# A change to a kernel

A Trainium2 kernel in raw Bass. Each change is traced through the code before it is run; then its result is given, and at the end why.

## The inputs

From the reference program:

~~~python
kernel_name = 'mk_adj_preln_d2_adj_r2_c30c23'
~~~

The reference program's inputs, by name, type and shape:

~~~text
x: float32 [8, 1024, 128]
adj: float32 [1024, 1024]
L0_gnn_W: float32 [128, 128]
L0_gnn_b_lin: float32 [128]
L0_gnn_b: float32 [128]
L1_gnn_Wc: float32 [128, 128]
L1_gnn_bc: float32 [128]
L1_gnn_g1: float32 [128]
L1_gnn_be1: float32 [128]
L1_gnn_Wq: float32 [128, 128]
L1_gnn_Wk: float32 [128, 128]
L1_gnn_Wv: float32 [128, 128]
L1_gnn_Wo: float32 [128, 128]
L1_gnn_bo: float32 [128]
L1_gnn_g2: float32 [128]
L1_gnn_be2: float32 [128]
L1_gnn_W1: float32 [128, 256]
L1_gnn_b1: float32 [256]
L1_gnn_W2: float32 [256, 128]
L1_gnn_b2: float32 [128]
L1_gnn_g3: float32 [128]
L1_gnn_be3: float32 [128]
~~~

## The kernel

This version passes the check below. Parts that the changes do not touch are left out, as marked.

~~~python
from contextlib import ExitStack
import concourse.bass as bass
from concourse import mybir
F32 = mybir.dt.float32
BF16 = mybir.dt.bfloat16
FP8 = mybir.dt.float8e4
ALU = mybir.AluOpType
ACT = mybir.ActivationFunctionType
AX = mybir.AxisListType
P = 128
B, N, D, H = 8, 1024, 128, 4
T = N // P
HALF = N // 2
HT = T // 2
HD = D // H
HID = 2 * D
HC = HID // P
EPS = 1e-5
FAR = 2.0 ** 100
# ... lines 20 to 27 stand in the diff
            if not (last and s in prep) and not (first and s in post)]
def bc(ap, n):
    return ap.rearrange("p (k o) -> p k o", o=1).to_broadcast([ap.shape[0], ap.shape[1], n])
def build(nc, x, adj, W, b_lin, b, Wc, bcv, g1, be1, Wq, Wk, Wv, Wo, bo, g2, be2, W1, b1, W2, b2, g3, be3, out):
    x1_dram = nc.dram_tensor("after_block1", (B, N, D), F32, kind="Internal").ap()
    with ExitStack() as ctx:
        sb = lambda n, s, d: ctx.enter_context(nc.sbuf_tensor(n, s, d))
        banks = ctx.enter_context(nc.psum_tensor("banks", [P, 8, HALF], F32))
        shared = {
            "ident": sb("ident", [P, P], F32),
            "neg_half": sb("neg_half", [P, T], F32),
            "adjT": sb("adjT", [P, T, N], FP8),
            "off": sb("off", [P, T, N], BF16),
            "two_over_lam": sb("two_over_lam", [P, 1], F32),
        }
        block1(nc, x, adj, W, b_lin, b, x1_dram, banks, shared)
        block2(nc, x1_dram, Wc, bcv, g1, be1, Wq, Wk, Wv, Wo, bo, g2, be2, W1, b1, W2, b2, g3, be3, out, banks, shared)
def arrivals(bt, par):
    return (bt // 2 + 1 if isinstance(bt, int) else (bt - par) // 2 + 1) * 16
# ... lines 47 to 50 left out
def block1(nc, x, adj, W, b_lin, b, x1_dram, banks, shared):
    with ExitStack() as ctx:
# ... lines 53 to 65 left out
        xin = sb("xin", [P, 2, T, D], F32)
# ... lines 67 to 78 left out
        stats = sb("stats", [P, T, 6], F32)
# ... lines 80 to 99 left out
        x_in = [sem(f"x_in{k}") for k in range(2)]
# ... lines 101 to 112 left out
        h0_done = sem("h0_done")
# ... lines 114 to 121 left out
        tlo_ready = sem("tlo_ready")
        thi_ready = sem("thi_ready")
        ptlo_done = sem("ptlo_done")
        pthi_done = sem("pthi_done")
        av_done = sem("av_done")
        oT_done = sem("oT_done")
        rden_done = sem("rden_done")
        y_done = sem("y_done")
        tot_done = sem("tot_done")
        v_step = sem("v_step")
        v_ready = sem("v_ready")
        fin_step = sem("fin_step")
        lam_done = sem("lam_done")
        held_pool = sem("held_pool")
        held_dve = sem("held_dve")
        held_sp = sem("held_sp")
# ... lines 138 to 145 stand in the diff
            return {u: [s for s in AUX1[u] if s in order] for u in AUX1}, order
        def base(bt):
            if isinstance(bt, int):
                return 6 if bt == 0 else 4 + PER * bt
            return bt * PER + 4
        def batches(eng, body):
            body(0, 0, 0)
            with eng.Fori(0, (B - 2) // 2) as i:
                for k in (1, 2):
                    body(i * 2 + k, k % 2, None)
            body(B - 1, (B - 1) % 2, B - 1)
        block = ctx.enter_context(nc.Block())
        @block.sync
        def _(sp):
            def hold(s, value):
                sp.wait_ge(s, value)
                sp.sem_inc(held_sp, 1)
            sp.sem_inc(x1_out, 16)
            sp.dma_start(xin[:, 0], rows(x[0])).then_inc(x_in[0], 16)
            for t in range(T):
                sp.dma_start(adj_f[:, t, :], adj[P * t:P * (t + 1), :]).then_inc(adj_in[t], 16)
            sp.dma_start(w_sb[:, :], W).then_inc(consts_in, 16)
            sp.dma_start(blin_col[:, :], b_lin.rearrange("(d o) -> d o", o=1)).then_inc(consts_in, 16)
            sp.dma_start(b_row[:, :], across(b)).then_inc(consts_in, 16)
            sp.dma_start(xin[:, 1], rows(x[1])).then_inc(x_in[1], 16)
            def body(bt, par, bk):
                if bk != 0:
                    pieces, order = lists(bk)
                    hold(aux_free, base(bt) + order.index("ot1") + 1)
                    sp.dma_start(rows(x1_dram[bt - 1] if isinstance(bt, int) else
# ... lines 176 to 181 stand in the diff
            with sp.Fori(0, (B - 2) // 2) as i:
                for k in (1, 2):
                    load(i * 2 + k, k % 2)
                    body(i * 2 + k, k % 2, None)
            body(B - 1, (B - 1) % 2, B - 1)
            _, order = lists(B - 1)
            sp.wait_ge(aux_free, base(B - 1) + len(order) + 2)
            sp.dma_start(rows(x1_dram[B - 1]), xn[:, :, :]).then_inc(x1_out, 16)
            sp.wait_ge(x1_out, 16 * (B + 1))
        @block.gpsimd
        def _(pool):
            for m in (ident, identb, far_diag):
                nc.gpsimd.memset(m[:, :], 0.0).then_inc(zeroed, 1)
            nc.gpsimd.memset(ones[:, :], 1.0).then_inc(zeroed, 1)
            nc.gpsimd.memset(neg_half[:, :], -0.5).then_inc(zeroed, 1)
            nc.gpsimd.memset(v[:, :], 1.0 / N).then_inc(zeroed, 1)
# ... lines 198 to 201 left out
            def hold(s, value):
                pool.wait_ge(s, value)
                pool.sem_inc(held_pool, 1)
            def split_v(n, m):
                if m is not None:
                    hold(v_step, n)
                nc.gpsimd.tensor_scalar(vp[:, :, 0], v[:, :], 1.0, 0.0, ALU.mult, ALU.add).then_inc(v_step, 1)
                hold(v_step, n + 1)
                nc.gpsimd.tensor_tensor(vr1[:, :], v[:, :], vp[:, :, 0], ALU.subtract).then_inc(v_step, 1)
                hold(v_step, n + 2)
                nc.gpsimd.tensor_scalar(vp[:, :, 1], vr1[:, :], 1.0, 0.0, ALU.mult, ALU.add).then_inc(v_step, 1)
                hold(v_step, n + 3)
                nc.gpsimd.tensor_tensor(vp[:, :, 2], vr1[:, :], vp[:, :, 1], ALU.subtract).then_inc(v_step, 1)
                hold(v_step, n + 4)
                pool.sem_inc(v_ready, 1)
            def ln_scale(n):
                hold(mv_done, n * 1 + 1)
                nc.gpsimd.tensor_scalar(ve[:, :], mv[:, :, 1], 1.0, EPS, ALU.mult, ALU.add).then_inc(ve_done, 1)
# ... lines 220 to 226 stand in the diff
            split_v(0, None)
# ... lines 228 to 235 stand in the diff
                if bk is None or bk > 1:
                    hold(aux_free, base(bt))
# ... lines 238 to 249 stand in the diff
                                nc.gpsimd.tensor_tensor(vsum[:, :], v[:, :], y[:, :], ALU.add).then_inc(v_step, 1)
                        if s == "norm":
# ... lines 252 to 258 stand in the diff
            act.sem_inc(oT_done, 1)
            for j in range(T):
# ... lines 261 to 269 stand in the diff
            def prep(s, value, par):
                if s in ("h0T0", "h0T1"):
                    k = int(s[-1])
                    act.wait_ge(aux_ready, value)
                    nc.scalar.activation(h0T[:, HALF * k:HALF * (k + 1)], aux, ACT.Copy).then_inc(aux_free, 1)
                if s in ("hT0", "hT1"):
                    k = int(s[-1])
                    act.wait_ge(aux_ready, value)
                    nc.scalar.activation(hT[:, par, HALF * k:HALF * (k + 1)], aux, ACT.Identity, bias=blin_col[:, 0:1])\
                        .then_inc(aux_free, 1)
                if s in ("hrow0", "hrow1"):
                    k = int(s[-1])
                    act.wait_ge(aux_ready, value)
                    nc.scalar.activation(hrow[:, par, HT * k:HT * (k + 1), :].rearrange("p t d -> p (t d)"), aux, ACT.Copy)\
# ... lines 284 to 290 stand in the diff
                act.wait_ge(max_done, U + 1)
                if not isinstance(U, int) or U >= 2:
                    act.wait_ge(thi_ready, U - 1)
                nc.scalar.activation(prob[:, u % 2, :], scores[u % 2], ACT.Exp, bias=nmax[:, u:u + 1],
                                     accum_out=den[:, par, u:u + 1]).then_inc(exp_done, 1)
            def evac_hi(ub, u):
                U = ub * T + u
                act.wait_ge(thi_ready, U + 1)
                g = u // GROUP
                if u % GROUP == 0 and (not isinstance(U, int) or U >= 2 * GROUP):
                    act.wait_ge(av_done, ub * 2 + g - 1)
                c = P * (u % GROUP)
                nc.scalar.activation(pt[:, g, HT:T, c:c + P],
                                     banks[:, BANK_T + 1, :].rearrange("p (t n) -> p t n", t=HT), ACT.Copy)\
                    .then_inc(pthi_done, 1)
            def copy_out(g, half, value):
                act.wait_ge(av_done, g + 1)
                if value is not None:
                    act.wait_ge(aux_ready, value)
                nc.scalar.activation(oT[:, HALF * half:HALF * (half + 1)], obank, ACT.Copy).then_inc(oT_done, 1)
# ... lines 311 to 319 stand in the diff
                    if bk != 0 or u >= 2:
                        evac_hi(bt if u >= 2 else bt - 1, (u - 2) % T)
                    if u == 1 and bk != 0:
                        copy_out(bt * 2 - 2, 0, base(bt))
                    if u == 5 and bk != 0:
# ... lines 325 to 330 stand in the diff
                evac_hi(B - 1, u)
            _, order = lists(B - 1)
            copy_out(2 * B - 2, 0, base(B - 1) + len(order))
            copy_out(2 * B - 1, 1, None)
        @block.vector
        def _(dve):
            def hold(s, value):
                dve.wait_ge(s, value)
                dve.sem_inc(held_dve, 1)
# ... lines 340 to 357 stand in the diff
            dve.wait_ge(sym_ready, T)
            for j in range(T):
                nc.vector.tensor_scalar(off[:, j, :], off[:, j, :], -1.0, 1.0, ALU.mult, ALU.add).then_inc(off_ready, 1)
            dve.wait_ge(off_ready, T)
            def mask_unit(U, u):
                dve.wait_ge(s_ready, U + 1)
                if not isinstance(U, int) or U >= 2:
                    hold(masked, U - 1)
                nc.vector.scalar_tensor_tensor(out=z[:, u % 2, :], in0=scores[u % 2], scalar=0.0, in1=off[:, u, :],
                                               op0=ALU.is_equal, op1=ALU.max).then_inc(z_done, 1)
            def max_unit(U, u):
                hold(masked, U + 1)
                if not isinstance(U, int) or U >= T:
                    hold(exp_done, U - T + 1)
                nc.vector.tensor_reduce(nmax[:, u:u + 1], scores[u % 2], AX.X, ALU.max, negate=True).then_inc(max_done, 1)
            def evac_lo(ub, u):
                U = ub * T + u
                hold(tlo_ready, U + 1)
                g = u // GROUP
                if u % GROUP == 0 and (not isinstance(U, int) or U >= 2 * GROUP):
                    dve.wait_ge(av_done, ub * 2 + g - 1)
                c = P * (u % GROUP)
# ... lines 380 to 394 stand in the diff
                    nc.vector.tensor_reduce(tot[:, :], aux[:, 0:T], AX.X, ALU.add).then_inc(fin_step, 1)
                    hold(fin_step, bt * 2 + 1)
                    dve.sem_inc(aux_free, 1)
                    nc.vector.tensor_scalar(tot2[:, :], tot[:, :], TINY, None, ALU.max).then_inc(fin_step, 1)
                    hold(fin_step, bt * 2 + 2)
                    nc.vector.reciprocal(rtot[:, :], tot2[:, :]).then_inc(tot_done, 1)
            def output(s, value, n, par):
                k = int(s[-1])
                if k == 0:
                    hold(exp_done, (n + 1) * T)
                    nc.vector.reciprocal(rden[:, :], den[:, par, :]).then_inc(rden_done, 1)
                    hold(rden_done, n * 1 + 1)
                    if not isinstance(n, int) or n > 0:
                        hold(x1_out, n * 16 + 16)
                hold(aux_ready, value)
                hold(xb_done, n * 1 + 1)
                for q in range(HT):
                    t = HT * k + q
                    ins = nc.vector.scalar_tensor_tensor(out=xn[:, t, :], in0=aux[:, P * q:P * (q + 1)], scalar=rden[:, t:t + 1],
                                                         in1=xb[:, par, t, :], op0=ALU.mult, op1=ALU.add)
                ins.then_inc(aux_free, 1)
# ... lines 416 to 433 stand in the diff
            for u in (T - 2, T - 1):
                evac_lo(B - 1, u)
            for k in range(2):
                output(f"ot{k}", end + k + 1, B - 1, (B - 1) % 2)
            dve.wait_ge(aux_ready, end + 3)
            nc.vector.tensor_reduce(y[:, :], aux[:, 0:3 * T].rearrange("p (t k) -> p t k", k=3), AX.X, ALU.add)\
                .then_inc(aux_free, 1)
            dve.wait_ge(aux_free, end + 3)
            nc.vector.tensor_tensor_reduce(junk[:, :], v[:, :], y[:, :], 1.0, 0.0, ALU.mult, ALU.add, nd[:, 0:1])\
                .then_inc(fin_step, 1)
            nc.vector.tensor_tensor_reduce(junk2[:, :], v[:, :], v[:, :], 1.0, 0.0, ALU.mult, ALU.add, nd[:, 1:2])\
                .then_inc(fin_step, 1)
            dve.wait_ge(aux_ready, end + 4)
            nc.vector.tensor_copy(fin[:, 0:2], aux[:, 0:2]).then_inc(fin_step, 1)
            n = 2 * B + 3
            for ins in (lambda: nc.vector.tensor_scalar(fin[:, 2:3], fin[:, 1:2], TINY, None, ALU.max),
# ... lines 450 to 458 left out
                nc.vector.tensor_scalar(off[:, j, :], off[:, j, :], -FAR, None, ALU.mult).then_inc(off_ready, 1)
            dve.wait_ge(off_ready, 2 * T)
        @block.tensor
        def _(pe):
            pe.wait_ge(idents, 3)
            for j in range(T):
                if j == 0:
                    pe.wait_ge(adj_bf, T)
                if j >= 4:
                    pe.wait_ge(adjT_copied, j - 3)
                for i in range(T):
                    ins = nc.tensor.transpose(banks[:, j % 4, :].bitcast(BF16)[:, P * i:P * (i + 1)],
                                              off[:, i, P * j:P * (j + 1)], identb[:, :])
                ins.then_inc(adjT_ready, 1)
            def prep(s, value, par, n):
                k = int(s[-1])
# ... lines 475 to 481 stand in the diff
                if s in ("hT0", "hT1"):
                    ins = nc.tensor.matmul(aux, w_sb[:, :], h0T[:, HALF * k:HALF * (k + 1)], start=True, stop=True)
                if s in ("hrow0", "hrow1"):
                    for q in range(HT):
                        t = HT * k + q
                        ins = nc.tensor.transpose(aux[:, P * q:P * (q + 1)], hT[:, par, P * t:P * (t + 1)], ident[:, :])
                ins.then_inc(aux_ready, 1)
            def power(s, value, n):
                pe.wait_ge(aux_free, value - 1)
                pe.wait_ge(v_ready, n) if s != "norm" else pe.wait_ge(v_step, n)
                if s == "norm":
                    nc.tensor.matmul(aux[:, 0:T], ones[:, :], vsum[:, :], start=True, stop=True).then_inc(aux_ready, 1)
                    return
                for j in range(T):
                    for i in range(T):
                        ins = nc.tensor.matmul(aux[:, 3 * j:3 * j + 3], sym[:, i, P * j:P * (j + 1)], vp[:, i, :],
                                               start=(i == 0), stop=(i == T - 1))
                ins.then_inc(aux_ready, 1)
# ... lines 500 to 512 left out
            def lower_unit(U, u):
                pe.wait_ge(z_done, U + 1)
                for k in range(2):
                    ins = nc.tensor.matmul(scores[u % 2][:, HALF * k:HALF * (k + 1)], far_diag[:, :],
                                           z[:, u % 2, HALF * k:HALF * (k + 1)], start=False, stop=True, skip_group_check=True)
                ins.then_inc(masked, 1)
            def transpose_unit(U, u):
                pe.wait_ge(exp_done, U + 1)
                for half, (free, ready) in enumerate(((ptlo_done, tlo_ready), (pthi_done, thi_ready))):
                    if not isinstance(U, int) or U >= 1:
                        pe.wait_ge(free, U * 1)
                    for q in range(HT):
                        t = HT * half + q
                        ins = nc.tensor.transpose(banks[:, BANK_T + half, P * q:P * (q + 1)],
                                                  prob[:, u % 2, P * t:P * (t + 1)], ident[:, :])
                    ins.then_inc(ready, 1)
            def values_chunk(g, gpar, par, c):
                if c == 0:
                    pe.wait_ge(ptlo_done, (g + 1) * GROUP)
                    pe.wait_ge(pthi_done, (g + 1) * GROUP)
                    pe.wait_ge(oT_done, g + 1)
                for j in (2 * c, 2 * c + 1):
                    ins = nc.tensor.matmul(obank, hrow[:, par, j, :], pt[:, gpar, j, :], start=(j == 0), stop=(j == T - 1))
                if c == 3:
# ... lines 537 to 543 stand in the diff
                ins.then_inc(aux_ready, 1)
            def body(bt, par, bk):
                pieces, order = lists(bk)
                U0 = bt * T
                for u in range(T):
                    if u == 0:
                        pe.wait_ge(aux_free, base(bt))
                    scores_unit(U0 + u, u, par)
                    if bk != 0 or u >= 2:
                        transpose_unit(U0 + u - 2, (u - 2) % T)
                    if u < 2 and bk != 0:
                        values_chunk(bt * 2 - 2, 0, 1 - par, u + 2)
                    if 2 <= u < 6 and bk != 0:
# ... lines 557 to 562 stand in the diff
                            prep(s, value, 1 - par, bt + 1)
# ... lines 564 to 573 stand in the diff
            for u in (T - 2, T - 1):
                transpose_unit((B - 1) * T + u, u)
            for c in (2, 3):
                values_chunk(2 * B - 2, 0, (B - 1) % 2, c)
            for c in range(4):
# ... lines 579 to 596 stand in the diff
BANKED = ("h1t0", "h1t1", "g0", "g1", "ag0", "ag1", "x1t0", "x1t1", "q0", "q1", "k0", "k1", "v0", "v1",
          "or0", "or1", "ot0", "ot1", "wo0", "wo1", "x2t0", "x2t1", "w10", "w11", "w12", "w13", "w20", "w21")
UNITS = T * H
QT = 2
QN = QT * P
QU = QT * H
AV_AT = (10, 12)
COPY_AT = 13
def block2(nc, x1_dram, Wc, bcv, g1, be1, Wq, Wk, Wv, Wo, bo, g2, be2, W1, b1, W2, b2, g3, be3, out, banks, shared):
    SCALE = float(HD) ** -0.5
    parts_dram = nc.dram_tensor("parts_of_q_and_k", (2, 3, D, N), BF16, kind="Internal").ap()
    with ExitStack() as ctx:
        sb = lambda n, s, d: ctx.enter_context(nc.sbuf_tensor(n, s, d))
        sem = lambda n: ctx.enter_context(nc.semaphore(n))
        ident, neg_half, adjT, off, two_over_lam = (shared[k] for k in ("ident", "neg_half", "adjT", "off", "two_over_lam"))
        pt = sb("pt2", [P, 2, T, H, QN], F32)
# ... lines 613 to 617 left out
        x1b = sb("x1b", [P, 2, T, D], F32)
# ... lines 619 to 628 left out
        vecs = {n: sb("v_" + n, [P, D], F32) for n in ("bc", "g1", "be1", "bo", "g2", "be2", "b2", "g3", "be3")}
# ... lines 630 to 634 left out
        for c in ("next", "last"):
            ln[c] = dict(stats=sb("stats_" + c, [P, T, 6], F32), mv=sb("mv_" + c, [P, T, 2], F32),
# ... lines 637 to 641 left out
        x_in = sem("x_in2")
# ... lines 643 to 682 left out
        oT_done = sem("oT_done2")
# ... lines 684 to 689 left out
        auxr = aux.rearrange("p (t d) -> p t d", t=HT)
# ... lines 691 to 701 left out
        PER = len(BANKED)
        PREP = [s for u in sorted(BESIDE) for half in BESIDE[u] for s in half if s not in POST2]
        POST = [s for u in sorted(BESIDE) for half in BESIDE[u] for s in half if s in POST2]
        def beside(bk):
            keep = lambda s: not (bk == 0 and s in POST2) and not (bk == B - 1 and s not in POST2)
            table = {u: [[s for s in half if keep(s)] for half in BESIDE.get(u, ([], []))] for u in range(UNITS)}
            order = [s for u in range(UNITS) for half in table[u] for s in half if s in BANKED]
            return table, order
        def base(bt):
            return PER // 2 if isinstance(bt, int) and bt == 0 else bt * PER
# ... lines 712 to 729 left out
        def _(sp):
            def hold(s, value):
                sp.wait_ge(s, value)
                sp.sem_inc(held_sp, 1)
# ... lines 734 to 740 left out
            for n, src in (("bc", bcv), ("g1", g1), ("be1", be1), ("bo", bo), ("g2", g2), ("be2", be2), ("b2", b2),
                           ("g3", g3), ("be3", be3)):
                sp.dma_start(vecs[n][:, :], across(src)).then_inc(consts_in, 16)
            def step(s, n, par):
                if s == "ln1_stats0":
                    if not isinstance(n, int) or n > 0:
                        hold(x1b_done, n * 1)
                    sp.dma_start(h1x[:, :, :], one(x1_dram, n)).then_inc(x_in, 16)
                if s in ("qstack", "kstack"):
                    k = "qk".index(s[0])
# ... lines 751 to 760 left out
            def post_step(s, n, value):
                if s == "ln3_stats0":
# ... lines 763 to 766 left out
            def body(bt, par, bk):
                table, order = beside(bk)
                for u in range(UNITS):
                    for s in table[u][0] + table[u][1]:
                        step(s, bt + 1, 1 - par) if s not in POST2 else \
                            post_step(s, bt - 1, base(bt) + order.index("w21") + 1)
            batches(sp, body)
            for s in POST:
                post_step(s, B - 1, base(B - 1) + PER)
            sp.wait_ge(out_done, 16 * (B + 1))
        @block.gpsimd
        def _(pool):
            def hold(s, value):
                pool.wait_ge(s, value)
                pool.sem_inc(held_pool, 1)
# ... lines 782 to 796 left out
            def step(s, n, par):
                if s == "ln1_stats1":
# ... lines 799 to 802 left out
                if s == "gsplit":
# ... lines 804 to 807 left out
                if s == "gmid":
# ... lines 809 to 811 left out
                if s == "lng_stats1":
                    scale("next", n, 1)
                if s == "lng_apply1":
                    hold(lng_applied, n * 1 + 1)
                    nc.gpsimd.tensor_tensor(gf, gf, rows_b("g1"), ALU.mult).then_inc(lng_affine, 1)
                    hold(lng_affine, n * 2 + 1)
                    nc.gpsimd.tensor_tensor(gf, gf, rows_b("be1"), ALU.add).then_inc(lng_affine, 1)
                if s == "x1b":
                    hold(x1_done, n * 1 + 1)
                    nc.gpsimd.tensor_tensor(x1b[:, par], h1x[:, :, :], rows_b("bo"), ALU.add).then_inc(x1b_done, 1)
                if s in ("q1", "k1"):
                    k = "qk".index(s[0])
# ... lines 824 to 829 left out
            def post_step(s, n):
                if s == "ln2_stats1":
                    scale("last", n, 0)
                if s == "ln2_apply1":
# ... lines 834 to 837 left out
                if s == "w11":
                    hold(hid_done, n * 4 + 1)
                    nc.gpsimd.tensor_tensor(post[:, :, :], post[:, :, :], rows_b("b2"), ALU.add).then_inc(x2b_done, 1)
                if s == "ln3_stats1":
                    scale("last", n, 1)
                if s == "ln3_apply1":
# ... lines 844 to 860 left out
        def _(act):
            def step(s, n, par, value):
                k = int(s[-1]) if s in BANKED else 0
                cols = slice(HALF * k, HALF * (k + 1))
                tiles = slice(HT * k, HT * (k + 1))
                if s in ("ln1_relu0", "ln1_relu1"):
                    act.wait_ge(nmr_done, n * 1 + 1)
                    L = ln["next"]
                    half = int(s[-1])
                    for t in range(HT * half, HT * (half + 1)):
# ... lines 871 to 873 left out
                if s in ("h1t0", "h1t1", "x1t0", "x1t1"):
                    act.wait_ge(aux_ready, value)
                    nc.scalar.activation(fT[:, cols], aux, ACT.Copy).then_inc(aux_free, 1)
                if s in ("g0", "g1"):
# ... lines 878 to 881 left out
                if s in ("q0", "q1", "k0", "k1"):
                    act.wait_ge(aux_ready, value)
                    nc.scalar.activation(parts[:, 3 * "qk".index(s[0]), cols], aux, ACT.Copy).then_inc(hi_done, 1)
                if s in ("v0", "v1"):
                    act.wait_ge(aux_ready, value)
                    nc.scalar.activation(vrow[:, par, tiles, :], auxr, ACT.Copy).then_inc(aux_free, 1)
            def post_step(s, n, value):
                k = int(s[-1]) if s in BANKED else 0
                if s in ("ot0", "ot1", "x2t0", "x2t1"):
                    act.wait_ge(aux_ready, value)
                    nc.scalar.activation(fT[:, HALF * k:HALF * (k + 1)], aux, ACT.Copy).then_inc(aux_free, 1)
                if s in ("w10", "w11", "w12", "w13"):
# ... lines 894 to 903 left out
                if s == "gelu":
                    act.wait_ge(hid_done, n * 4 + 4)
                    nc.scalar.activation(hidT, hidT, ACT.Gelu).then_inc(gelu_done, 1)
                if s == "res":
# ... lines 908 to 910 left out
            def exp_unit(bt, u, par):
                U = bt * UNITS + u
# ... lines 913 to 917 left out
            def evac_hi(bt, u):
# ... lines 919 to 923 left out
                nc.scalar.activation(pt[:, q % 2, HT:T, h, P * i:P * (i + 1)],
                                     banks[:, BANK_T + 1, :].rearrange("p (t n) -> p t n", t=HT), ACT.Copy)\
                    .then_inc(pthi_done, 1)
            def copy_out(bt, q, value):
# ... lines 928 to 930 left out
                nc.scalar.activation(oT[:, QN * q:QN * (q + 1)], obank, ACT.Copy).then_inc(oT_done, 1)
# ... lines 932 to 936 left out
            def body(bt, par, bk):
                table, order = beside(bk)
                def aside(half, u):
                    for s in table[u][half]:
                        value = base(bt) + order.index(s) + 1 if s in BANKED else None
                        step(s, bt + 1, 1 - par, value) if s not in POST2 else post_step(s, bt - 1, value)
                for u in range(UNITS):
# ... lines 944 to 949 left out
                    if found and not (found[1] and bk == 0):
                        q, ago = found
                        copy_out(bt - ago, q, base(bt) + order.index("or1") + 1 if q == 0 and bk != 0 else None)
# ... lines 953 to 958 left out
            value = base(B - 1) + PER // 2
# ... lines 960 to 963 left out
        def _(dve):
            def hold(s, value):
                dve.wait_ge(s, value)
                dve.sem_inc(held_dve, 1)
            dve.wait_ge(consts_in, 16 * NV)
            def statistics(c, n, k, src, half):
                L = ln[c]
                i = n * 2 + k
                for t in range(HT * half, HT * (half + 1)):
                    ins = nc.vector.bn_stats(L["stats"][:, t, :], src[:, t, :])
                if half == 0:
# ... lines 975 to 979 left out
                for t in range(T):
                    ins = nc.vector.bn_aggr(L["mv"][:, t, :], L["stats"][:, t, :])
                ins.then_inc(L["mv_done"], 1)
            def apply(c, n, k, rows_, half, done):
                L = ln[c]
                dve.wait_ge(L["rstd_done"], n * 2 + k + 1)
                for t in range(HT * half, HT * (half + 1)):
                    ins = nc.vector.tensor_scalar(rows_[:, t, :], rows_[:, t, :], L["nm"][:, t:t + 1], L["rstd"][:, t:t + 1],
                                                  ALU.add, ALU.mult)
                if half == 1:
                    ins.then_inc(done, 1)
            def step(s, n, value):
                k = int(s[-1]) if s[-1] in "01" else 0
                cols = slice(HALF * k, HALF * (k + 1))
                tiles = slice(HT * k, HT * (k + 1))
                if s in ("ln1_stats0", "ln1_stats1"):
                    dve.wait_ge(x_in, n * 16 + 16)
                    statistics("next", n, 0, h1x, k)
                if s == "gsplit":
# ... lines 999 to 1002 left out
                if s == "gmid":
                    dve.wait_ge(grem_done, n * 1 + 1)
                    nc.vector.tensor_copy(parts[:, 1, :], rem).then_inc(gmid_done, 1)
                if s in ("ag0", "ag1"):
# ... lines 1007 to 1011 left out
                if s in ("lng_stats0", "lng_stats1"):
                    dve.wait_ge(aux_free, value)
                    statistics("next", n, 1, gf, k)
                if s in ("lng_apply0", "lng_apply1"):
                    apply("next", n, 1, gf, k, lng_applied)
                if s == "lng_relu":
# ... lines 1018 to 1020 left out
                if s in ("q0", "q1", "k0", "k1"):
                    q = "qk".index(s[0])
# ... lines 1023 to 1028 left out
            def post_step(s, n, value, par):
                k = int(s[-1]) if s[-1] in "01" else 0
                tiles = slice(HT * k, HT * (k + 1))
                if s == "or0":
# ... lines 1033 to 1036 left out
                if s in ("or0", "or1"):
                    dve.wait_ge(aux_ready, value)
                    by_head = lambda a: a.rearrange("p (g d) -> p g d", d=HD)
                    nc.vector.tensor_tensor(by_head(flat(post[:, tiles, :])), by_head(aux),
                                            bc(rden[:, HT * H * k:HT * H * (k + 1)], HD), ALU.mult).then_inc(aux_free, 1)
                if s in ("wo0", "wo1"):
                    dve.wait_ge(aux_ready, value)
                    dve.wait_ge(x1b_done, n * 1 + 1)
                    nc.vector.tensor_tensor(flat(post[:, tiles, :]), aux, flat(x1b[:, par, tiles, :]), ALU.add)\
                        .then_inc(aux_free, 1)
                if s in ("ln2_stats0", "ln2_stats1"):
                    dve.wait_ge(aux_free, value)
                    statistics("last", n, 0, post, k)
                if s in ("ln2_apply0", "ln2_apply1"):
                    apply("last", n, 0, post, k, ln2_applied)
                if s in ("w20", "w21"):
# ... lines 1053 to 1056 left out
                if s in ("ln3_stats0", "ln3_stats1"):
                    dve.wait_ge(aux_free, value)
                    statistics("last", n, 1, post, k)
                if s in ("ln3_apply0", "ln3_apply1"):
                    apply("last", n, 1, post, k, ln3_applied)
            def low_unit(bt, u):
                U = bt * UNITS + u
# ... lines 1064 to 1066 left out
            def evac_lo(bt, u):
# ... lines 1068 to 1072 left out
                nc.vector.tensor_copy(pt[:, q % 2, 0:HT, h, P * i:P * (i + 1)],
                                      banks[:, BANK_T, :].rearrange("p (t n) -> p t n", t=HT)).then_inc(ptlo_done, 1)
# ... lines 1075 to 1081 left out
            def body(bt, par, bk):
                table, order = beside(bk)
                seen = [base(bt)]
                def aside(half, u):
                    for s in table[u][half]:
                        if s in BANKED:
                            seen[0] = base(bt) + order.index(s) + 1
# ... lines 1089 to 1099 left out
            value = base(B - 1) + PER // 2
# ... lines 1101 to 1104 left out
        def _(pe):
            pe.wait_ge(consts_in, 16 * NV)
            def turn(src, k, nodes_in_rows):
                for q in range(HT):
                    t = HT * k + q
# ... lines 1110 to 1112 left out
            def times(w, k):
                for q in range(HT):
                    t = HT * k + q
# ... lines 1116 to 1120 left out
            def convolve(t):
                q = t % HT
# ... lines 1123 to 1127 left out
            def step(s, n, par, value):
                k = int(s[-1]) if s in BANKED else 0
                if s in BANKED and s not in ("ag0", "ag1"):
                    bank_free(value)
                if s in ("ag0a", "ag1a"):
                    bank_free(value + 1)
                    if s == "ag0a":
# ... lines 1135 to 1137 left out
                    for t in (HT * k, HT * k + 1):
                        convolve(t)
                if s in ("ag0", "ag1"):
                    for t in (HT * k + 2, HT * k + 3):
                        ins = convolve(t)
                if s in ("h1t0", "h1t1"):
# ... lines 1144 to 1146 left out
                if s in ("g0", "g1"):
                    ins = times(wts["c"][:, :], k)
                if s in ("x1t0", "x1t1"):
# ... lines 1150 to 1152 left out
                if s in ("q0", "q1", "k0", "k1"):
                    ins = nc.tensor.matmul(aux, wts[s[0]][:, :], fT[:, HALF * k:HALF * (k + 1)], start=True, stop=True)
                if s in ("v0", "v1"):
# ... lines 1156 to 1158 left out
            def post_step(s, n, value):
# ... lines 1160 to 1163 left out
                if s in ("or0", "or1"):
                    if k == 0:
                        pe.wait_ge(oT_done, (n + 1) * (T // QT))
                    ins = turn(oT, k, False)
                if s in ("ot0", "ot1"):
                    ins = turn(post, k, True)
                if s in ("wo0", "wo1"):
                    ins = times(wts["o"][:, :], k)
                if s in ("x2t0", "x2t1"):
# ... lines 1173 to 1175 left out
                if s in ("w10", "w11", "w12", "w13"):
                    c, half = k // 2, k % 2
                    ins = nc.tensor.matmul(aux, w1_sb[:, P * c:P * (c + 1)], fT[:, HALF * half:HALF * (half + 1)],
                                           start=True, stop=True)
                if s in ("w20", "w21"):
                    if k == 0:
                        pe.wait_ge(gelu_done, n * 1 + 1)
                    for q in range(HT):
                        t = HT * k + q
# ... lines 1185 to 1188 left out
            def scores_unit(bt, u, par):
                U = bt * UNITS + u
# ... lines 1191 to 1198 left out
            def transpose_unit(bt, u):
                U = bt * UNITS + u
                pe.wait_ge(exp_done, U + 1)
                for half, (free, ready) in enumerate(((ptlo_done, tlo_ready), (pthi_done, thi_ready))):
                    if not isinstance(U, int) or U >= 1:
                        pe.wait_ge(free, U * 1)
                    for q in range(HT):
                        t = HT * half + q
                        ins = nc.tensor.transpose(banks[:, BANK_T + half, P * q:P * (q + 1)],
                                                  prob[:, u % 2, P * t:P * (t + 1)], ident[:, :])
                    ins.then_inc(ready, 1)
            def values_half(bt, q, par, half):
                g = bt * (T // QT) + q
                if half == 0:
                    pe.wait_ge(ptlo_done, bt * UNITS + (q + 1) * QU)
                    pe.wait_ge(pthi_done, bt * UNITS + (q + 1) * QU)
                    if not isinstance(g, int) or g >= 1:
                        pe.wait_ge(oT_done, g * 1)
                for j in range(HT * half, HT * (half + 1)):
# ... lines 1218 to 1221 left out
                if half == 1:
# ... lines 1223 to 1228 left out
            def body(bt, par, bk):
                table, order = beside(bk)
                def aside(half, u):
                    for s in table[u][half]:
                        if s in BANKED or s in ("ag0a", "ag1a"):
                            value = base(bt) + order.index(s) + 1 if s in BANKED else base(bt) + order.index(s[:3])
                            step(s, bt + 1, 1 - par, value) if s not in POST2 else post_step(s, bt - 1, value)
                for u in range(UNITS):
# ... lines 1237 to 1243 left out
                    for half, at in enumerate(AV_AT):
                        found = quarters(u, at)
                        if found and not (found[1] and bk == 0):
                            q, ago = found
                            values_half(bt - ago, q, par if ago == 0 else 1 - par, half)
# ... lines 1249 to 1252 left out
            for half in range(2):
                values_half(B - 1, T // QT - 1, (B - 1) % 2, half)
            value = base(B - 1) + PER // 2
# ... lines 1256 to 1276 left out
~~~

## The check

Each version is built for the chip and then run in the instruction-level simulator with its race detector on. The run must end, and the outputs must be finite and agree with the reference within bounds. A version can fail by a data race, a semaphore race, a deadlock, NaN or inf, wrong values, a read of memory that it has not written, or a refusal by the build. The simulator fills memory that was never written with NaN and refuses most reads of bytes that still belong to an earlier tile.

## Change 1, to the kernel above

~~~diff
--- before.py
+++ after.py
@@ -20,8 +20,10 @@
 TINY = 1e-30
 GROUP = 4
 BANK_T, BANK_O, BANK_AUX = 4, 6, 7
-AUX1 = {0: ["pw0"], 1: ["pw1"], 2: ["h0T0"], 3: ["h0T1", "pw2"], 4: ["hT0"], 5: ["hT1", "norm"],
-        6: ["hrow0", "ot0"], 7: ["hrow1", "ot1"]}
+AUX1 = {0: ["pw0"], 1: [], 2: ["ot0"], 3: ["pw1", "h0T0"], 4: ["h0T1", "hT0"], 5: ["hT1", "norm"],
+        6: ["hrow0", "ot1"], 7: ["hrow1"]}
+LN_AT = (0, 1)
+RELU_AT = (2, 3)
 PREP1 = ["h0T0", "h0T1", "hT0", "hT1", "hrow0", "hrow1"]
 def aux_list(table, first, last, prep, post):
     return [s for u in sorted(table) for s in table[u]
@@ -138,8 +140,9 @@
         aux = banks[:, BANK_AUX, :]
         obank = banks[:, BANK_O, :]
         scores = [banks[:, 2 * k:2 * k + 2, :].rearrange("p a n -> p (a n)") for k in range(2)]
-        PER = 12
-        VSTEPS = 16
+        PER = 11
+        PW = 2
+        VSTEPS = 5 * PW + 1
         def lists(bk):
             first, last = bk is not None and bk == 0, bk is not None and bk == B - 1
             order = aux_list(AUX1, first, last, PREP1, ("ot0", "ot1"))
@@ -176,6 +179,7 @@
                                       x1_dram[bass.ds(bt - 1, 1)].rearrange("o n d -> (o n) d")),
                                  xn[:, :, :]).then_inc(x1_out, 16)
             def load(bt, par):
+                hold(h0_done, bt * 2)
                 hold(xb_done, bt * 1)
                 sp.dma_start(xin[:, 1 - par], rows(x[bt + 1] if isinstance(bt, int) else
                              x[bass.ds(bt + 1, 1)].rearrange("o n d -> (o n) d"))).then_inc(x_in[1 - par], 16)
@@ -220,7 +224,7 @@
                 nc.gpsimd.tensor_scalar(nm[:, :], mv[:, :, 0], -1.0, 0.0, ALU.mult, ALU.add).then_inc(ve_done, 1)
                 hold(ve_done, n * 2 + 2)
                 if not isinstance(n, int) or n > 0:
-                    hold(h0_done, n * 1)
+                    hold(h0_done, n * 2)
                 nc.gpsimd.tensor_tensor(rstd[:, :], ve[:, :], neg_half[:, :], ALU.pow).then_inc(rstd_done, 1)
                 hold(rstd_done, n * 2 + 1)
                 nc.gpsimd.tensor_tensor(nmr[:, :], nm[:, :], rstd[:, :], ALU.mult).then_inc(rstd_done, 1)
@@ -228,8 +232,6 @@
             ln_scale(0)
             def body(bt, par, bk):
                 pieces, order = lists(bk)
-                if bk != B - 1:
-                    ln_scale(bt + 1)
                 if bk == 0:
                     hold(consts_in, 48)
                 hold(x_in[par], arrivals(bt, par))
@@ -238,12 +240,14 @@
                 nc.gpsimd.tensor_tensor(xb[:, par], xin[:, par], b_row[:, :].rearrange("p (o d) -> p o d", o=1)
                                         .to_broadcast([P, T, D]), ALU.add).then_inc(xb_done, 1)
                 for u in range(T):
+                    if u == LN_AT[1] and bk != B - 1:
+                        ln_scale(bt + 1)
                     for s in pieces[u]:
                         k = 4 + bt * VSTEPS
-                        if s in ("pw0", "pw1", "pw2"):
+                        if s in ("pw0", "pw1"):
                             n = int(s[2])
-                            hold(y_done, bt * 3 + n + 1)
-                            if n < 2:
+                            hold(y_done, bt * PW + n + 1)
+                            if n < PW - 1:
                                 nc.gpsimd.tensor_tensor(v[:, :], v[:, :], y[:, :], ALU.add).then_inc(v_step, 1)
                                 split_v(k + 5 * n + 1, 0)
                             else:
@@ -252,7 +256,7 @@
                             hold(tot_done, bt * 1 + 1)
                             nc.gpsimd.tensor_tensor(v[:, :], vsum[:, :], rtot[:, 0:1].to_broadcast([P, T]), ALU.mult)\
                                 .then_inc(v_step, 1)
-                            split_v(k + 12, 0)
+                            split_v(k + 5 * (PW - 1) + 2, 0)
             batches(pool, body)
         @block.scalar
         def _(act):
@@ -261,9 +265,9 @@
                 act.wait_ge(adjT_ready, j + 1)
                 nc.scalar.activation(adjT[:, j, :], banks[:, j % 4, :].bitcast(BF16), ACT.Copy, saturate=False)\
                     .then_inc(adjT_copied, 1)
-            def normalize(n, par):
+            def normalize(n, par, half):
                 act.wait_ge(rstd_done, n * 2 + 2)
-                for t in range(T):
+                for t in range(HT * half, HT * (half + 1)):
                     ins = nc.scalar.activation(h0[:, t, :], xin[:, par, t, :],
                                                ACT.Relu, bias=nmr[:, t:t + 1], scale=rstd[:, t:t + 1])
                 ins.then_inc(h0_done, 1)
@@ -284,7 +288,8 @@
                         .then_inc(aux_free, 1)
             act.wait_ge(consts_in, 48)
             act.wait_ge(x_in[0], 16)
-            normalize(0, 0)
+            for half in range(2):
+                normalize(0, 0, half)
             for n, s in enumerate(PREP1):
                 prep(s, n + 1, 0)
             def exp_unit(U, u, par):
@@ -311,9 +316,6 @@
             def body(bt, par, bk):
                 pieces, order = lists(bk)
                 U0 = bt * T
-                if bk != B - 1:
-                    act.wait_ge(x_in[1 - par], arrivals(bt + 1, 1 - par))
-                    normalize(bt + 1, 1 - par)
                 for u in range(T):
                     if bk != 0 or u >= 1:
                         exp_unit(U0 + u - 1, (u - 1) % T, par if u >= 1 else 1 - par)
@@ -325,6 +327,9 @@
                         copy_out(bt * 2 - 1, 1, None)
                     for s in pieces[u]:
                         prep(s, base(bt) + order.index(s) + 1, 1 - par)
+                    if u in RELU_AT and bk != B - 1:
+                        act.wait_ge(x_in[1 - par], arrivals(bt + 1, 1 - par))
+                        normalize(bt + 1, 1 - par, RELU_AT.index(u))
             batches(act, body)
             exp_unit(B * T - 1, T - 1, (B - 1) % 2)
             for u in (T - 2, T - 1):
@@ -340,18 +345,21 @@
             for t in range(T):
                 dve.wait_ge(adj_in[t], 16)
                 nc.vector.tensor_copy(off[:, t, :], adj_f[:, t, :]).then_inc(adj_bf, 1)
-            def ln_stats(n, par):
+            def ln_stats(n, par, half):
                 hold(x_in[par], arrivals(n, par))
+                for t in range(HT * half, HT * (half + 1)):
+                    ins = nc.vector.bn_stats(stats[:, t, :], xin[:, par, t, :])
+                if half == 0:
+                    return
                 if not isinstance(n, int) or n > 0:
                     hold(rstd_done, n * 2)
-                for t in range(T):
-                    ins = nc.vector.bn_stats(stats[:, t, :], xin[:, par, t, :])
                 ins.then_inc(stats_done, 1)
                 hold(stats_done, n * 1 + 1)
                 for t in range(T):
                     ins = nc.vector.bn_aggr(mv[:, t, :], stats[:, t, :])
                 ins.then_inc(mv_done, 1)
-            ln_stats(0, 0)
+            for half in range(2):
+                ln_stats(0, 0, half)
             for j in range(T):
                 dve.wait_ge(adjT_copied, j + 1)
                 nc.vector.tensor_tensor(sym[:, j, :], off[:, j, :], adjT[:, j, :], ALU.add).then_inc(sym_ready, 1)
@@ -380,15 +388,12 @@
                 nc.vector.tensor_copy(pt[:, g, 0:HT, c:c + P],
                                       banks[:, BANK_T, :].rearrange("p (t n) -> p t n", t=HT)).then_inc(ptlo_done, 1)
             def power(s, value, bt):
-                if s in ("pw0", "pw1", "pw2"):
+                if s in ("pw0", "pw1"):
                     hold(aux_ready, value)
-                    if int(s[2]) == 0:
-                        hold(v_ready, bt * 3 + 1)
-                    else:
-                        hold(v_ready, bt * 3 + 1 + int(s[2]))
+                    hold(v_ready, bt * PW + 1 + int(s[2]))
                     nc.vector.tensor_reduce(y[:, :], aux[:, 0:3 * T].rearrange("p (t k) -> p t k", k=3), AX.X, ALU.add)\
                         .then_inc(y_done, 1)
-                    hold(y_done, bt * 3 + int(s[2]) + 1)
+                    hold(y_done, bt * PW + int(s[2]) + 1)
                     dve.sem_inc(aux_free, 1)
                 if s == "norm":
                     hold(aux_ready, value)
@@ -416,18 +421,18 @@
             def body(bt, par, bk):
                 pieces, order = lists(bk)
                 U0 = bt * T
-                if bk != B - 1:
-                    ln_stats(bt + 1, 1 - par)
                 for u in range(T):
                     mask_unit(U0 + u, u)
                     if bk != 0 or u >= 2:
                         evac_lo(bt if u >= 2 else bt - 1, (u - 2) % T)
+                    max_unit(U0 + u, u)
                     for s in pieces[u]:
                         value = base(bt) + order.index(s) + 1
                         power(s, value, bt)
                         if s in ("ot0", "ot1"):
                             output(s, value, bt - 1, 1 - par)
-                    max_unit(U0 + u, u)
+                    if u in LN_AT and bk != B - 1:
+                        ln_stats(bt + 1, 1 - par, LN_AT.index(u))
             batches(dve, body)
             _, order = lists(B - 1)
             end = base(B - 1) + len(order)
@@ -475,7 +480,7 @@
                 if not isinstance(value, int) or value > 1:
                     pe.wait_ge(aux_free, value - 1)
                 if s == "h0T0":
-                    pe.wait_ge(h0_done, n * 1 + 1)
+                    pe.wait_ge(h0_done, n * 2 + 2)
                 if s in ("h0T0", "h0T1"):
                     for q in range(HT):
                         ins = nc.tensor.transpose(aux[:, P * q:P * (q + 1)], h0[:, HT * k + q, :], ident[:, :])
@@ -537,7 +542,7 @@
                     ins.then_inc(av_done, 1)
             def output(k, value, n):
                 pe.wait_ge(aux_free, value - 1)
-                pe.wait_ge(oT_done, (n + 1) * 2 + 1)
+                pe.wait_ge(oT_done, n * 2 + 2 + k)
                 for q in range(HT):
                     t = HT * k + q
                     ins = nc.tensor.transpose(aux[:, P * q:P * (q + 1)], oT[:, P * t:P * (t + 1)], ident[:, :])
@@ -557,6 +562,7 @@
                         values_chunk(bt * 2 - 1, 1, 1 - par, u - 2)
                     if u >= 6:
                         values_chunk(bt * 2, 0, par, u - 6)
+                    lower_unit(U0 + u, u)
                     for s in pieces[u]:
                         value = base(bt) + order.index(s) + 1
                         if s in PREP1:
@@ -564,10 +570,9 @@
                         elif s in ("ot0", "ot1"):
                             output(int(s[-1]), value, bt - 1)
                         elif s == "norm":
-                            power(s, value, bt * VSTEPS + 4 + 11)
+                            power(s, value, bt * VSTEPS + 4 + 5 * (PW - 1) + 1)
                         else:
-                            power(s, value, bt * 3 + 1 + int(s[2]))
-                    lower_unit(U0 + u, u)
+                            power(s, value, bt * PW + 1 + int(s[2]))
             batches(pe, body)
             _, order = lists(B - 1)
             end = base(B - 1) + len(order)
@@ -579,18 +584,18 @@
                 values_chunk(2 * B - 1, 1, (B - 1) % 2, c)
             for k in range(2):
                 output(k, end + k + 1, B - 1)
-            power("last", end + 3, B * 3 + 1)
+            power("last", end + 3, B * PW + 1)
             pe.wait_ge(aux_free, end + 3)
             pe.wait_ge(fin_step, 2 * B + 2)
             nc.tensor.matmul(aux[:, 0:2], ones[:, :], nd[:, :], start=True, stop=True).then_inc(aux_ready, 1)
 BESIDE = {
-    0: ([], ["ln1_stats0"]), 1: ([], ["ln1_stats1"]), 2: ([], ["ln1_relu0"]), 3: ([], ["ln1_relu1", "h1t0"]), 4: ([], ["h1t1"]),
-    5: (["g0"], ["g1"]), 6: (["or0"], ["or1", "gsplit"]), 7: (["ot0"], ["ot1"]), 8: (["wo0"], ["wo1", "gmid"]),
-    9: ([], ["ln2_stats0"]), 10: ([], ["ag0a", "ln2_stats1"]), 11: (["ag0"], ["lng_stats0"]), 12: ([], ["ln2_apply0"]),
-    13: (["ag1a"], ["ln2_apply1"]), 14: (["ag1"], ["lng_stats1"]), 15: ([], ["lng_apply0"]), 16: ([], ["lng_apply1"]),
-    18: ([], ["lng_relu"]), 19: (["x1t0"], ["x1t1"]), 20: ([], ["q0"]), 21: (["q1"], ["k0", "qstack"]),
-    22: (["k1"], ["v0", "kstack"]), 23: (["v1"], ["x2t0", "x1b"]), 24: (["x2t1"], ["w10"]), 25: (["w11", "w12"], ["w13", "gelu"]),
-    27: (["w20"], ["w21", "ln3_stats0"]), 28: ([], ["ln3_stats1"]), 29: (["ln3_apply0"], ["ln3_apply1"]), 31: ([], ["res"]),
+    0: ([], ["ln1_stats0"]), 1: ([], ["ln1_stats1"]), 2: ([], ["ln1_relu0"]), 3: ([], ["ln1_relu1"]), 4: ([], ["h1t0"]),
+    5: (["h1t1"], ["g0"]), 6: (["g1"], ["or0", "gsplit"]), 7: (["or1"], ["ot0"]), 8: (["ot1"], ["wo0", "gmid"]),
+    9: (["wo1"], ["ln2_stats0"]), 10: ([], ["ln2_stats1"]), 11: (["ag0a"], []), 12: (["ag0"], ["ln2_apply0"]),
+    13: (["ag1a"], ["ln2_apply1"]), 14: (["ag1"], ["lng_stats0"]), 15: ([], ["lng_stats1"]), 17: ([], ["lng_apply0"]), 18: ([], ["lng_apply1"]),
+    20: ([], ["lng_relu"]), 21: (["x1t0"], ["x1t1"]), 22: (["q0"], ["q1", "qstack"]), 23: (["v0"], ["v1"]),
+    24: (["k0"], ["k1", "kstack", "x1b"]), 25: ([], ["x2t0"]), 26: (["x2t1"], ["w10"]), 27: (["w11"], ["w12"]), 28: (["w13"], ["gelu"]),
+    29: ([], ["w20"]), 30: (["w21"], ["ln3_stats0", "ln3_stats1"]), 31: (["ln3_apply0"], ["ln3_apply1", "res"]),
 }
 POST2 = ("or0", "or1", "ot0", "ot1", "wo0", "wo1", "ln2_stats0", "ln2_stats1", "ln2_apply0", "ln2_apply1", "x2t0", "x2t1",
          "w10", "w11", "w12", "w13", "gelu", "w20", "w21", "ln3_stats0", "ln3_stats1", "ln3_apply0", "ln3_apply1", "res")
~~~

### Trace

1. The diff, hunk by hunk.
- AUX1: new order, "pw2" dropped, `LN_AT = (0, 1)` and `RELU_AT = (2, 3)` added; touches bank 7 (`aux`).
- PER 12→11, `PW = 2`, VSTEPS 16→11.
- SP `load`: new `hold(h0_done, bt * 2)` before `xin` is overwritten.
- Pool: `hold(h0_done, n * 2)`; `ln_scale(bt + 1)` moves to u = 1; power counts use PW.
- ACT: `normalize` is split in halves, each with its own `h0_done` increment; it moves from the body's head to u = 2 and 3, after the `prep` loop.
- DVE: `ln_stats` is split in halves at u = 0 and 1; `max_unit` goes before the pieces; counts of `v_ready` and `y_done`.
- PE: `h0T0` waits for `n * 2 + 2`; `output` waits for `n * 2 + 2 + k`; `lower_unit` goes before the pieces; power counts.
- Block 2: BESIDE is rescheduled.

2. Does PER agree with the list? The full order is pw0, ot0, pw1, h0T0, h0T1, hT0, hT1, norm, hrow0, ot1, hrow1: 11 entries. Batch 0 drops ot0 and ot1, leaving 9, and base(0) = 6, so 15 = 4 + 11·1 = base(1). The last batch keeps pw0, ot0, pw1, norm, ot1: base(7) = 81, end = 86. The counts match.

3. Do the `v_step` counts agree? Before the bodies there are 4. With k = 4 + 11·bt: the add at pw0 gives k+1, its split gives k+5, `vsum` at pw1 gives k+6, norm's product gives k+7, and its split gives k+11. `split_v(k + 5 * (PW - 1) + 2, 0)` is k+7, and PE's norm waits for k+6. `v_ready` rises by 2 a batch from 1, so pw0 waits for 2bt+1, pw1 for 2bt+2, and the final power for 17. `y_done` rises by 2 a batch. All agree.

4. Does `output` wait for the right half of `oT`? ACT adds one `oT_done` beforehand. Half 0 of batch n is then increment 2n+2 and half 1 is 2n+3; `n * 2 + 2 + k` equals these. ACT copies half 0 at u = 1 and half 1 at u = 5, ahead of ot0 at u = 2 and ot1 at u = 6. Closed by those numbers.

5. Can SP overwrite `xin` too early? load(1) writes `xin[:, 0]` with x[2]. It holds for `h0_done` ≥ 2 (both halves of batch 0, since the prologue calls `for half in range(2): normalize(0, 0, half)`) and for `xb_done` ≥ 1. The `bn_stats` reads precede these halves through `mv_done` and `rstd_done`. The new hold closes this one.

6. Half 0 of `bn_stats` now runs ahead of `hold(rstd_done, n * 2)`. Can it overwrite `stats` that the earlier `bn_aggr` still reads? For n = 1, `mask_unit(0, 0)` has already waited on `s_ready`. The scores come from hT, which comes from h0, behind `rstd_done` and so behind `mv_done` of batch 0. That wait orders the write after the read.

7. Now ACT's body, batch 0, by hand (bt = 0, par = 0, bk = 0). The lines in each unit stand in this order: `exp_unit`, `evac_hi`, `copy_out`, then `for s in pieces[u]: prep(s, base(bt) + order.index(s) + 1, 1 - par)`, then `if u in RELU_AT and bk != B - 1:` with its wait and `normalize(bt + 1, 1 - par, RELU_AT.index(u))`.
- Before the body: `h0_done` = 2 from `normalize(0, 0, half)`.
- u = 0, 1: pieces are ["pw0"] and []; `prep` matches neither and issues nothing for them.
- u = 2: pieces become [] once ot0 is dropped; normalize(1, 1, 0) runs for t = 0..3, and `h0_done` becomes 3. Its inputs exist: DVE finished `ln_stats(1, ·, 1)` at u = 1 and Pool runs `ln_scale(1)` at its u = 1.
- u = 3: pieces are ["pw1", "h0T0"]. `prep("pw1")` issues nothing. `prep("h0T0")` comes next, with value = base(0) + 2 + 1 = 9, and issues `act.wait_ge(aux_ready, 9)`. Only after it stands normalize(1, 1, 1).

8. Can `aux_ready` reach 9 before normalize(1, 1, 1)? The prologue's six preps give 6; pw0 and pw1 give 7 and 8. The ninth is PE's own h0T0 at u = 3. PE calls `prep(s, value, 1 - par, bt + 1)`, so n = 1, and runs `pe.wait_ge(h0_done, n * 1 + 1)` in the old text, `pe.wait_ge(h0_done, n * 2 + 2)` in the new: it needs 4. `h0_done` stands at 3.

9. Is there another increment of either semaphore that breaks the tie? `h0_done` is raised only by `ins.then_inc(h0_done, 1)` in `normalize`, on ACT. The remaining call for batch 1 is the one behind ACT's wait. Later PE instructions that raise `aux_ready` (h0T1, hT0 and on) stand behind PE's wait in its own stream. Each engine follows its own program counter, and a wait stops that stream; the Trainium skill gives each engine its own instruction stream with semaphores as the only link, so nothing reorders ACT's later ACTIVATE past the wait.

10. Does the old text show the same knot? There `normalize(bt + 1, 1 - par)` stood before the unit loop, so it preceded every `prep`. The two-unit spread put its second half at the same u as h0T0 but behind it in the unit. The cycle is: ACT waits for `aux_ready` 9, PE waits for `h0_done` 4, and 4 can come only from ACT after its wait. It holds for every batch below 7 and strikes first in batch 0.

11. Could something else strike sooner? `lower_unit` before the pieces still waits for `z_done`, which DVE issues in `mask_unit` before its pieces; `max_unit` holds `masked`, which PE now raises before the pieces. Units 0 to 2 run on. In BESIDE the decisive bodies in block 2 are partly left out, and block 2 comes after block 1 in program order on each engine, so it is never reached there.

12. Weighing: the counters, the split of `oT` and the new `load` hold all check out. The one fault is the ACT/PE cycle at u = 3 of batch 0; it depends on no timing, so it is met on every schedule. The forecast is a hang in block 1, with ACT at `aux_ready` 9 and PE at `h0_done` 4.

Verdict before the run: it deadlocks (chance of passing: 3 in 100).

### Result

The version deadlocked.

~~~text
DeadlockException: Deadlock detected!
simulate(): machine quiescent with 22 timeline(s) still parked — deadlock:
  Core 0: PE waits for ACT, ACT waits for PE.
  The program has branches, so an instruction said to be still to come may never run.
  Core 0: PE is stuck at I-2043 (Matmult, kernel.py:486): h0_done (Sem123) is 3 and must be >= 4. ACT I-546 (Activation, kernel.py:271) would add 1, but comes 5 instructions after I-540, where ACT is stuck; 4 more instructions would add to it.
  Core 0: ACT is stuck at I-540 (Activation, kernel.py:278): aux_ready (Sem125) is 8 and must be >= 9. PE I-2046 (Matmult, kernel.py:486) would add 1, but comes 3 instructions after I-2043, where PE is stuck; 37 more instructions would add to it.
~~~

## Trying a fix

Step 8 found this fault: with `aux_ready` at 8 the Activation at I-540 needs 9, while PE's Matmult at I-2043 has `h0_done` at 3 and needs 4. ACT's I-546 would give it, five instructions later. Issuing the second half of `normalize` before `prep("h0T0")` in the same unit breaks the circle.

~~~diff
--- before.py
+++ after.py
@@ -326,9 +326,9 @@
                     if u == 5 and bk != 0:
                         copy_out(bt * 2 - 1, 1, None)
-                    for s in pieces[u]:
-                        prep(s, base(bt) + order.index(s) + 1, 1 - par)
                     if u in RELU_AT and bk != B - 1:
                         act.wait_ge(x_in[1 - par], arrivals(bt + 1, 1 - par))
                         normalize(bt + 1, 1 - par, RELU_AT.index(u))
+                    for s in pieces[u]:
+                        prep(s, base(bt) + order.index(s) + 1, 1 - par)
             batches(act, body)
             exp_unit(B * T - 1, T - 1, (B - 1) % 2)
~~~

ACT now raises `h0_done` to 4 before it waits for `aux_ready` 9. That half needs only `x_in` and `rstd_done`, which DVE and Pool supply from their units 0 and 1, and the earlier readers of `h0` were passed in the previous batch. No count changes. What remains is what the hang hid: the new `BESIDE` order with its left-out bodies, and the accuracy of two power steps a batch instead of three. Both look sound where printed, so a pass is likelier than not. Chance of passing: 79 in 100.

The patched version passed the check.

The run confirms the cure in the simulator; the patched version was not run on a chip. Block 2's new `BESIDE` order and the two power steps passed only together with the rest. The patch keeps every part of the change; at u = 3 the `h0T0` copy now stands behind four ACTIVATEs. The forecast credits `x_in` to DVE and Pool, but SP raises it: `.then_inc(x_in[1], 16)`.

## Why change 1 failed

The deciding rule comes from the code and the message: an engine's stream stops at a wait, so an increment placed behind the wait cannot help to satisfy it. The Trainium skill agrees, giving each engine its own stream linked only by semaphores. The original kernel was protected because its whole `normalize(bt + 1, 1 - par)` stood before the unit loop. A chip would hang too (not run).

The trace in hindsight. The forecast before the first run was right, and steps 7 and 8 decided it. Step 9 found the only remaining increment for batch 1 behind ACT's wait, which the message confirms. Step 11 set block 2 aside, with its bodies partly left out, because it is not reached, and ran the `masked` and `z_done` order only partly by hand; the pass of the patched version, which keeps these lines, shows that they do no harm in the simulator.

To carry over. When work that feeds another engine is moved from ahead of a loop into one of its units, check its place within the unit: on the same engine it must come before any wait whose increment depends on that work.
